# A change to a kernel

A Trainium2 kernel in raw Bass. Each change is traced through the code before it is run; then its result is given, and at the end why.

## The inputs

From the reference program:

~~~python
kernel_name = 'mk_prb_d1_jaxref_r4_ea524c'
_drawn_inputs = setup_inputs
def setup_inputs(seed: int=0):
    np.random.seed(seed)
    _w = jnp.asarray
    def _L0_attn_setup():
        import jax, jax.numpy as jnp
        import numpy as np
        B, S, D = (4, 512, 256)
        DK, DV = (256, 256)
        key = jax.random.key(seed)
        ks = jax.random.split(key, 5)
        x = jax.random.normal(ks[0], (B, S, D), dtype=jnp.float32)
        scale = 1.0 / np.sqrt(D)
        Wq = jax.random.normal(ks[1], (D, DK), dtype=jnp.float32) * scale
        Wk = jax.random.normal(ks[2], (D, DK), dtype=jnp.float32) * scale
        Wv = jax.random.normal(ks[3], (D, DV), dtype=jnp.float32) * scale
        Wo = jax.random.normal(ks[4], (DV, DV), dtype=jnp.float32) * (1.0 / np.sqrt(DV))
        return {'x': x, 'Wq': Wq, 'Wk': Wk, 'Wv': Wv, 'Wo': Wo}
    _L0_attn_in = _L0_attn_setup()
    def _L0_ffn_setup():
        import jax, jax.numpy as jnp
        import numpy as np
        D_IN, D_HID = (256, 1024)
        def _ternary(key, shape):
            return jax.random.randint(key, shape, -1, 2).astype(jnp.float32)
        def _tlin(x, w, s):
            return jnp.einsum('bsi,oi->bso', x, w) * s
        key = jax.random.key(seed)
        ks = jax.random.split(key, 12)
        inv = lambda fan: 1.0 / np.sqrt(fan).astype(np.float32)
        return {'x': jax.random.normal(ks[0], (4, 512, D_IN), dtype=jnp.float32), 'w1_w': _ternary(ks[1], (D_HID, D_IN)), 'w1_s': jax.random.uniform(ks[2], (D_HID,), dtype=jnp.float32) * inv(D_IN), 'w2_w': _ternary(ks[3], (D_HID, D_IN)), 'w2_s': jax.random.uniform(ks[4], (D_HID,), dtype=jnp.float32) * inv(D_IN), 'h1_w': _ternary(ks[5], (D_HID, D_HID)), 'h1_s': jax.random.uniform(ks[6], (D_HID,), dtype=jnp.float32) * inv(D_HID), 'h2_w': _ternary(ks[7], (D_HID, D_HID)), 'h2_s': jax.random.uniform(ks[8], (D_HID,), dtype=jnp.float32) * inv(D_HID), 'w3_w': _ternary(ks[9], (D_IN, D_HID)), 'w3_s': jax.random.uniform(ks[10], (D_IN,), dtype=jnp.float32) * inv(D_HID)}
    _L0_ffn_in = _L0_ffn_setup()
    _d = {'L0_attn_x': _L0_attn_in['x'], 'L0_attn_Wq': _L0_attn_in['Wq'], 'L0_attn_Wk': _L0_attn_in['Wk'], 'L0_attn_Wv': _L0_attn_in['Wv'], 'L0_attn_Wo': _L0_attn_in['Wo'], 'L0_ffn_w1_w': _L0_ffn_in['w1_w'], 'L0_ffn_w1_s': _L0_ffn_in['w1_s'], 'L0_ffn_w2_w': _L0_ffn_in['w2_w'], 'L0_ffn_w2_s': _L0_ffn_in['w2_s'], 'L0_ffn_h1_w': _L0_ffn_in['h1_w'], 'L0_ffn_h1_s': _L0_ffn_in['h1_s'], 'L0_ffn_h2_w': _L0_ffn_in['h2_w'], 'L0_ffn_h2_s': _L0_ffn_in['h2_s'], 'L0_ffn_w3_w': _L0_ffn_in['w3_w'], 'L0_ffn_w3_s': _L0_ffn_in['w3_s']}
    _x0 = _d['L0_attn_x']
    _d['L0_attn_x'] = jax.random.normal(jax.random.fold_in(jax.random.key(seed), 1), (2, 2048, 256), dtype=_x0.dtype)
    del _x0
    return _d
def setup_inputs(seed=0):
    import zlib
    import numpy as np
    out = dict(_drawn_inputs(seed))
    spreads = {}
    factors = {}
    for name, (base, spread) in spreads.items():
        noise = np.random.default_rng([zlib.crc32(name.encode()), seed]).standard_normal(out[name].shape)
        drawn = base * np.exp(spread * noise) if base else spread * noise
        out[name] = jnp.asarray(drawn.astype(out[name].dtype))
    for name, factor in factors.items():
        out[name] = (out[name] * factor).astype(out[name].dtype)
    return out
~~~

## The kernel

This version passes the check below. Parts that the changes do not touch are left out, as marked.

~~~python
from contextlib import ExitStack
import concourse.bass as bass
from concourse import mybir
F32 = mybir.dt.float32
F32R = mybir.dt.float32r
BF16 = mybir.dt.bfloat16
I32 = mybir.dt.int32
U32 = mybir.dt.uint32
ALU = mybir.AluOpType
ACT = mybir.ActivationFunctionType
X = mybir.AxisListType.X
P = 128
BANK = 512
B, S, D = 2, 2048, 256
HID = 1024
KD = D // P
KH = HID // P
GROUP = BANK
GROUPS = S // GROUP
TILES = S // P
PER = GROUP // P
CHUNKS = B * GROUPS
LN_EPS = 1e-5
MASKED = -3.0e38
LOW_BITS = 12
MISC_BANKS = (4, 5, 6)
OUT_BANK = 7
PT_SLOTS = 4
RES_SLOTS = 4
W1, W2, H1, H2, W3 = 0, KD * HID, 2 * KD * HID, 2 * KD * HID + KH * HID, 2 * KD * HID + 2 * KH * HID
WCOLS = W3 + KH * D
LOAD = 2048
LOADS = WCOLS // LOAD
CHECK = 512
def pieces(t):
    return t // PER + 1
def width(t, c):
    return BANK if c < t // PER else (t % PER + 1) * P
def piece(t, c=0):
    return sum(pieces(i) for i in range(t)) + c
PIECES = piece(TILES)
AHEAD = 3
def scores_at(t, c):
    return t if t < PER else c
def last_at(t, c):
    if t < PER:
        return None
    return (t - 1, c) if t > PER and c < pieces(t - 1) else (c, 0)
def scored(t):
    if t < PER - 1:
        return [t + AHEAD] if t + AHEAD < PER else []
    return [t + 1] if t + 1 < TILES else []
def transposed(t):
    if t < PER:
        return [(i, 0) for i in range(t + (t > 0), min(t + 2, PER))]
    return [(t, c) for c in range(min(2, pieces(t)))]
def misc_order():
    order = [("xT", 0, 0), ("xT", 0, 1), ("y", 0, 0), ("y", 0, 1), ("v", 0, 0), ("v", 0, 1)]
    for t in range(TILES):
        g = t // PER + 1
        order += [("pT", i, c) for i, c in transposed(t)]
        if g < GROUPS and t % PER == 2:
            order += [("xT", g, 0), ("xT", g, 1)]
        if g < GROUPS and t % PER == 3:
            order += [("y", g, 0), ("y", g, 1), ("v", g, 0), ("v", g, 1)]
        order += [("pT", t, c) for c in range(2, pieces(t))]
    return {use: n for n, use in enumerate(order)}
MISC = misc_order()
SIDE_USE, SIDE_BANK = ("v", 0, 1), S // BANK - 1
RING = [use for use in MISC if use != SIDE_USE]
assert len(RING) % len(MISC_BANKS) == 0
MISC0 = 2
A_BANK = MISC_BANKS[RING.index(("y", 0, 0)) % len(MISC_BANKS)]
def misc_bank(use):
    return SIDE_BANK if use == SIDE_USE else MISC_BANKS[RING.index(use) % len(MISC_BANKS)]
def misc_count(b, use, ahead=0):
    return b * len(MISC) + (ahead * len(MISC) + MISC0 + MISC[use] + 1)
def build(nc, x, wqT, wkT, wvT, wo, ffn_w, s1, s2, sh1, sh2, s3, out):
    xf = x.rearrange("b s d -> (b s) d")
    outf = out.rearrange("b s d -> (b s) d")
    raw_w = nc.dram_tensor("raw_w", [LOADS, P, LOAD], F32, kind="Internal").ap()
    xn_dram = nc.dram_tensor("xn_dram", [CHUNKS * P, 2 * KD * GROUP], F32, kind="Internal").ap()
    res_dram = nc.dram_tensor("res_dram", [B * S, D], F32, kind="Internal").ap()
    with ExitStack() as ctx:
        def sb(name, shape, dt):
            return ctx.enter_context(nc.sbuf_tensor(name, shape, dt))
        def sem(name):
            return ctx.enter_context(nc.semaphore(name))
        weights = sb("weights", [P, WCOLS], F32R)
        XT, VV, YT, PT = 0, 2 * KD * S, 2 * KD * S + 2 * TILES * D, 2 * KD * S + 2 * TILES * D + 2 * KD * GROUP
        REGION = PT + PT_SLOTS * 2 * BANK
# ... lines 92 to 96 left out
        CHUNK_COLS, HID_COLS = 2 * KD * GROUP, 2 * KH * GROUP
# ... lines 98 to 102 left out
        attn_w = probs[:, :].rearrange("p (w k n) -> p w k n", w=4, k=KD)
# ... lines 104 to 112 left out
        low_sum = sb("low_sum", [P, CHECK], U32)
        low_any = sb("low_any", [P, 1], F32)
        ones = sb("ones", [P, 1], F32)
        inexact = sb("inexact", [1, 1], I32)
# ... lines 117 to 132 left out
        ps = ctx.enter_context(nc.psum_tensor("ps", [P, 8, BANK], F32))
        qk_loaded = sem("qk_loaded")
        vo_loaded = sem("vo_loaded")
        consts_ready = sem("consts_ready")
# ... lines 137 to 142 left out
        moment_step = sem("moment_step")
        moments_done = sem("moments_done")
        log_done = sem("log_done")
        rstd0_done = sem("rstd0_done")
        newton_step = sem("newton_step")
        xn_ready = sem("xn_ready")
        misc_full = sem("misc_full")
        misc_hi = sem("misc_hi")
        misc_empty = sem("misc_empty")
        scores_full = sem("scores_full")
        pieces_max_done = sem("pieces_max_done")
        max_ready = sem("max_ready")
        probs_ready = sem("probs_ready")
        out_full = sem("out_full")
        norm_step = sem("norm_step")
        out_evacuated = sem("out_evacuated")
# ... lines 159 to 161 left out
        low_step = sem("low_step")
        low_ready = sem("low_ready")
        low_summed = sem("low_summed")
        inexact_ready = sem("inexact_ready")
# ... lines 166 to 176 left out
        def rows(first, n):
            return bass.ds(first, n)
        def in_range(first, most):
            return nc.s_assert_within(first, 0, most, skip_runtime_bounds_check_because="the branch leaves out the last")
        def group_rows(dram, first):
            return dram[rows(first, GROUP), :].rearrange("(r p) d -> p r d", p=P)
        @block.sync
        def _(sp):
            sp.dma_start(xs[:], group_rows(xf, 0)).then_inc(x_loaded, 16)
            for i, w in enumerate((wqT, wkT, wvT, wo)):
                sp.dma_start(attn_w[:, i], w.rearrange("(k p) n -> p k n", p=P)
                             ).then_inc(qk_loaded if i < 2 else vo_loaded, 16)
            for i, s in enumerate((s1, s2)):
                sp.dma_start(scale_in[:, i], s).then_inc(scales_loaded, 16)
            for i, s in enumerate((sh1, sh2)):
                sp.dma_start(scale_hid[:, i], s).then_inc(scales_loaded, 16)
            sp.dma_start(scale_out[:], s3.partition_broadcast(P)).then_inc(scales_loaded, 16)
            def load_res(first, t):
                sp.dma_start(res[:, t % RES_SLOTS], xf[rows(first + t * P, P), :]).then_inc(res_loaded[t % RES_SLOTS], 16)
            for t in range(RES_SLOTS - 1):
                load_res(0, t)
            def load_x(b, g, first, ahead=0):
                sp.wait_ge(misc_full, misc_count(b, ("xT", g, KD - 1), ahead))
                sp.dma_start(xs[:], group_rows(xf, first)).then_inc(x_loaded, 16)
            load_x(0, 0, GROUP)
            with sp.Fori(0, B) as b:
                def store_xn(g):
                    sp.wait_ge(misc_empty, misc_count(b, ("xT", g, 1)))
                    sp.dma_start(xn_dram[rows(b * (GROUPS * P) + g * P, P), :],
                                 xnT[:, g].rearrange("p l k n -> p (l k n)").bitcast(F32)
                                 ).then_inc(xn_stored, 16)
                for t in range(TILES):
# ... lines 209 to 212 left out
                    if t % PER == 0:
                        store_xn(g)
                    sp.wait_ge(out_evacuated, b * TILES + t + 2)
                    sp.dma_start(res_dram[rows(b * S + t * P, P), :], res[:, t % RES_SLOTS]
                                 ).then_inc(res_stored[t % RES_SLOTS], 16)
# ... lines 218 to 232 left out
            def load_res_chunk(first):
                sp.dma_start(res[:], group_rows(res_dram, first)).then_inc(res_chunk_loaded, 16)
# ... lines 235 to 237 left out
            with sp.Fori(0, CHUNKS // 2) as it:
                for u in range(2):
                    c = it * 2 + u
                    with sp.If(it < CHUNKS // 2 - 1):
                        sp.wait_ge(pre_full, c * 32 + 16)
                        sp.dma_start(chunk_x[:, u].rearrange("p l k n -> p (l k n)").bitcast(F32),
                                     xn_dram[rows(in_range(it * (2 * P) + (u + 2) * P, (CHUNKS - 1) * P), P), :]
                                     ).then_inc(chunk_loaded[u], 16)
                    sp.wait_ge(out_evacuated, c * PER + (B * TILES + 1 + PER))
                    sp.dma_start(group_rows(outf, it * (2 * GROUP) + u * GROUP), res[:]).then_inc(out_stored, 16)
                    if u == 0:
# ... lines 249 to 256 left out
        def _(pool):
            pool.memset(ident[:], 0.0).then_inc(pool_fill, 1)
            pool.memset(ident_h[:], 0.0).then_inc(pool_fill, 1)
            pool.memset(mask[:], 0.0).then_inc(pool_fill, 1)
            pool.memset(ones[:], 1.0).then_inc(consts_ready, 1)
            pool.wait_ge(pool_fill, 3)
            for i in (ident, ident_h):
                pool.affine_select(out=i[:], in_=i[:], pattern=[[-1, P]], compare_op=ALU.not_equal, fill=1.0,
                                   base=0, channel_multiplier=1).then_inc(consts_ready, 1)
            pool.affine_select(out=mask[:], in_=mask[:], pattern=[[-1, P]], compare_op=ALU.is_ge, fill=MASKED,
                               base=0, channel_multiplier=1).then_inc(consts_ready, 1)
            pool.memset(low_shift[:], 1 << (32 - LOW_BITS)).then_inc(low_step, 1)
            pool.memset(low_sum[:], 0).then_inc(low_step, 1)
            pool.wait_ge(x_loaded, 16)
            pool.wait_ge(qk_loaded, 32)
            pool.wait_ge(vo_loaded, 32)
            pool.dma_start(raw_w[0], ffn_w[0]).then_inc(raw_copied, 16)
            for n in range(LOADS):
                pool.wait_ge(raw_copied, 16 * (n + 1))
                pool.dma_start(weights[:, n * LOAD:(n + 1) * LOAD].bitcast(F32), raw_w[n]).then_inc(weights_loaded, 16)
                if n + 1 < LOADS:
                    pool.dma_start(raw_w[n + 1], ffn_w[n + 1]).then_inc(raw_copied, 16)
                pool.wait_ge(weights_loaded, 16 * (n + 1))
                with pool.Fori(0, LOAD // CHECK) as i:
                    at = i * 3 + (n * (LOAD // CHECK) * 3 + 2)
                    pool.wait_ge(low_step, at)
                    pool.tensor_tensor(low[:], weights[:, bass.ds(i * CHECK + n * LOAD, CHECK)].bitcast(U32),
                                       low_shift[:].to_broadcast([P, CHECK]), ALU.mult).then_inc(low_step, 1)
                    pool.wait_ge(low_step, at + 1)
                    pool.tensor_tensor(low[:], low[:], low_shift[:].to_broadcast([P, CHECK]), ALU.divide)\
                        .then_inc(low_step, 1)
                    pool.wait_ge(low_step, at + 2)
                    pool.tensor_tensor(low_sum[:], low_sum[:], low[:], ALU.add).then_inc(low_step, 1)
        @block.scalar
        def _(act):
            act.preload_act_table_set("natural_log_exp_and_others")
            def hi_of(b, use, dst, ahead=0):
                act.wait_ge(misc_full, misc_count(b, use, ahead))
                n = dst.shape[-1]
                act.copy(dst, ps[:, misc_bank(use), 0:n]).then_inc(misc_hi, 1)
            def hi_weights(i, bank, scale):
                act.wait_ge(misc_full, i + 1)
                act.activation(proj[:, i, 0].rearrange("p k n -> p (k n)"), ps[:, bank], ACT.Copy,
                               scale=scale).then_inc(misc_hi, 1)
            def ln_rstd(b, g):
                act.wait_ge(moments_done, b * GROUPS + g + 1)
                act.activation(log_var[:], d_var[:], ACT.Ln, scale=1.0 / D, bias=LN_EPS).then_inc(log_done, 1)
                act.wait_ge(log_done, b * GROUPS + g + 1)
                act.activation(rstd0[:], log_var[:], ACT.Exp, scale=-0.5).then_inc(rstd0_done, 1)
            def hi_xT(b, g, ahead=0):
                for k in range(KD):
                    hi_of(b, ("xT", g, k), xnT[:, g, 0, k], ahead)
            def hi_y(b, g, ahead=0):
                for m in range(KD):
                    hi_of(b, ("y", g, m), yT[:, 0, m], ahead)
            def hi_v(b, g, ahead=0):
                for h in range(2):
                    use = ("v", g, h)
                    act.wait_ge(misc_full, misc_count(b, use, ahead))
                    act.copy(val[:, g * PER + 2 * h:g * PER + 2 * h + 2, 0],
                             ps[:, misc_bank(use)].rearrange("p (t n) -> p t n", t=2)).then_inc(misc_hi, 1)
            def hi_pT(b, t, c):
                n = piece(t, c)
                if n >= PT_SLOTS:
                    act.wait_ge(out_full, b * PIECES + n - PT_SLOTS + 1)
                hi_of(b, ("pT", t, c), probsT[:, n % PT_SLOTS, 0, 0:width(t, c)])
            def exp(b, t, ahead=0):
                act.wait_ge(max_ready, b * TILES + (ahead * TILES + t + 1))
                for c in range(pieces(t)):
                    if last_at(t, c):
                        act.wait_ge(misc_full, misc_count(b, ("pT",) + last_at(t, c)))
                    n, r, at = width(t, c), t % PER, scores_at(t, c)
                    act.activation(probs[:, at * BANK:at * BANK + n], ps[:, at, 0:n], ACT.Exp,
                                   bias=neg_max[:, r:r + 1], accum_out=piece_sum[:, r, c:c + 1]
                                   ).then_inc(probs_ready, 1)
            hi_weights(0, A_BANK, float(D) ** -0.5)
            ln_rstd(0, 0)
            hi_weights(1, OUT_BANK, 1.0)
            hi_xT(0, 0)
            hi_y(0, 0)
            for t in range(AHEAD):
                exp(0, t)
            hi_v(0, 0)
            with act.Fori(0, B) as b:
                for t in range(TILES):
                    g = t // PER + 1
                    for i, c in transposed(t):
                        hi_pT(b, i, c)
                    if t % PER == 1 and g < GROUPS:
                        ln_rstd(b, g)
                    elif t % PER == 1:
                        with act.If(b < B - 1):
                            ln_rstd(b, GROUPS)
                    if g < GROUPS and t % PER == 2:
                        hi_xT(b, g)
                    if g < GROUPS and t % PER == 3:
                        hi_y(b, g)
# ... lines 354 to 358 left out
                with act.If(b < B - 1):
                    act.wait_ge(xn_stored, b * (16 * GROUPS) + 16 * GROUPS)
                    hi_xT(b, 0, 1)
                    hi_y(b, 0, 1)
                    for t in range(AHEAD):
                        exp(b, t, 1)
                    hi_v(b, 0, 1)
            act.wait_ge(scores_full, B * PIECES)
            act.wait_ge(xn_stored, B * 16 * GROUPS)
            for u in range(2):
                act.dma_start(chunk_x[:, u].rearrange("p l k n -> p (l k n)").bitcast(F32),
                              xn_dram[u * P:(u + 1) * P, :]).then_inc(chunk_loaded[u], 16)
            act.wait_ge(scales_loaded, 80)
            with act.Fori(0, CHUNKS // 2) as it:
                for u in range(2):
                    c = it * 2 + u
                    for n in range(3 * KH):
                        if n >= 4:
                            act.wait_ge(hid_ready, c * (3 * KH) + n - 3)
                        layer, j = divmod(n, KH)
                        if layer == 0:
                            act.wait_ge(pre_full, c * 32 + 2 * j + 1)
                            act.activation(act_out[:, n % 4], ps[:, 2 * (j % 2)], ACT.Silu,
                                           scale=scale_in[:, 0, j:j + 1]).then_inc(act_done, 1)
                        else:
                            act.wait_ge(pre_full, c * 32 + (2 + layer - 1) * KH + j + 1)
                            act.activation(act_out[:, n % 4], ps[:, j % 4], ACT.Gelu,
                                           scale=scale_hid[:, layer - 1, j:j + 1]).then_inc(act_done, 1)
        @block.vector
        def _(dve):
            def lo(dst, whole, hi, done):
                return dve.tensor_tensor(dst, whole, hi.bitcast(F32), ALU.subtract).then_inc(done, 1)
            def lo_weights(i, bank, scale):
                dve.wait_ge(misc_hi, i + 1)
                dve.scalar_tensor_tensor(
                    out=proj[:, i, 1].rearrange("p k n -> p (k n)"), in0=ps[:, bank], scalar=scale,
                    in1=proj[:, i, 0].rearrange("p k n -> p (k n)").bitcast(F32), op0=ALU.mult, op1=ALU.subtract
                ).then_inc(misc_empty, 1)
            def ln_moments(b, g):
                dve.wait_ge(x_loaded, b * (16 * GROUPS) + 16 * (g + 1))
                for r in range(PER):
                    last = dve.bn_stats(stats[:, r], xs[:, r])
                last.then_inc(stats_done, 1)
                at = b * (2 * GROUPS) + 2 * g
                dve.wait_ge(stats_done, b * GROUPS + g + 1)
                dve.tensor_tensor(halves[:, 0], stats[:, :, 1], stats[:, :, 4], ALU.add)
                dve.tensor_tensor(halves[:, 1], stats[:, :, 1], stats[:, :, 4], ALU.subtract)
                dve.tensor_tensor(halves[:, 2], stats[:, :, 2], stats[:, :, 5], ALU.add).then_inc(moment_step, 1)
                dve.wait_ge(moment_step, at + 1)
                dve.tensor_scalar(mean[:], halves[:, 0], 0.5, None, ALU.mult)
                dve.tensor_tensor(halves[:, 3], halves[:, 1], halves[:, 1], ALU.mult).then_inc(moment_step, 1)
                dve.wait_ge(moment_step, at + 2)
                dve.scalar_tensor_tensor(out=d_var[:], in0=halves[:, 3], scalar=D / 4, in1=halves[:, 2],
                                         op0=ALU.mult, op1=ALU.add).then_inc(moments_done, 1)
            def ln_apply(b, g):
                at = b * (3 * GROUPS) + 3 * g
                dve.wait_ge(rstd0_done, b * GROUPS + g + 1)
                dve.tensor_tensor(newton[:, 0], rstd0[:], rstd0[:], ALU.mult)
                dve.tensor_scalar(newton[:, 1], d_var[:], 1.0 / D, LN_EPS, ALU.mult, ALU.add)\
                   .then_inc(newton_step, 1)
                dve.wait_ge(newton_step, at + 1)
                dve.scalar_tensor_tensor(out=newton[:, 2], in0=newton[:, 0], scalar=-0.5, in1=newton[:, 1],
                                         op0=ALU.mult, op1=ALU.mult).then_inc(newton_step, 1)
                dve.wait_ge(newton_step, at + 2)
                dve.scalar_tensor_tensor(out=rstd[:], in0=newton[:, 2], scalar=1.5, in1=rstd0[:],
                                         op0=ALU.add, op1=ALU.mult).then_inc(newton_step, 1)
                dve.wait_ge(newton_step, at + 3)
                for r in range(PER):
                    last = dve.tensor_scalar(xs[:, r], xs[:, r], mean[:, r:r + 1], rstd[:, r:r + 1],
                                             ALU.subtract, ALU.mult)
                last.then_inc(xn_ready, 1)
            def lo_of(b, use, hi, dst, ahead):
                dve.wait_ge(misc_hi, misc_count(b, use, ahead))
                lo(dst, ps[:, misc_bank(use), 0:dst.shape[-1]], hi, misc_empty)
            def lo_xT(b, g, ahead=0):
                for k in range(KD):
                    lo_of(b, ("xT", g, k), xnT[:, g, 0, k], xnT[:, g, 1, k], ahead)
            def lo_y(b, g, ahead=0):
                for m in range(KD):
                    lo_of(b, ("y", g, m), yT[:, 0, m], yT[:, 1, m], ahead)
            def lo_v(b, g, ahead=0):
                for h in range(2):
                    use = ("v", g, h)
                    two = slice(g * PER + 2 * h, g * PER + 2 * h + 2)
                    dve.wait_ge(misc_hi, misc_count(b, use, ahead))
                    lo(val[:, two, 1], ps[:, misc_bank(use)].rearrange("p (t n) -> p t n", t=2),
                       val[:, two, 0], misc_empty)
            def lo_pT(b, t, c):
                slot, n = piece(t, c) % PT_SLOTS, width(t, c)
                lo_of(b, ("pT", t, c), probsT[:, slot, 0, 0:n], probsT[:, slot, 1, 0:n], 0)
            def row_max(b, t, ahead=0):
                n = pieces(t)
                for c in range(n):
                    dve.wait_ge(scores_full, b * PIECES + (ahead * PIECES + piece(t, c) + 1))
                    scores = ps[:, scores_at(t, c), 0:width(t, c)]
                    if n == 1:
                        dve.tensor_reduce(neg_max[:, t % PER:t % PER + 1], scores, X, ALU.max, negate=True)\
                           .then_inc(max_ready, 1)
                    else:
                        dve.tensor_reduce(piece_max[:, c:c + 1], scores, X, ALU.max)\
                           .then_inc(pieces_max_done, 1)
                if n > 1:
                    dve.wait_ge(pieces_max_done, b * (PIECES - PER) + piece(t) - PER + n)
                    dve.tensor_reduce(neg_max[:, t % PER:t % PER + 1], piece_max[:, 0:n], X, ALU.max, negate=True)\
                       .then_inc(max_ready, 1)
            def finish(b, t):
                n = pieces(t)
                at = b * (2 * TILES) + 2 * t
                dve.wait_ge(probs_ready, b * PIECES + piece(t, n))
                dve.tensor_reduce(row_sum[:], piece_sum[:, t % PER, 0:n], X, ALU.add).then_inc(norm_step, 1)
                dve.wait_ge(norm_step, at + 1)
                dve.reciprocal(row_inv[:], row_sum[:]).then_inc(norm_step, 1)
                dve.wait_ge(norm_step, at + 2)
                slot = t % RES_SLOTS
                dve.wait_ge(res_loaded[slot], b * (16 * PER) + 16 * (t // RES_SLOTS + 1))
                dve.wait_ge(out_full, b * PIECES + piece(t, n))
                dve.scalar_tensor_tensor(out=res[:, slot], in0=ps[:, OUT_BANK, 0:D], scalar=row_inv[:],
                                         in1=res[:, slot], op0=ALU.mult, op1=ALU.add).then_inc(out_evacuated, 1)
            ln_moments(0, 0)
            lo_weights(0, A_BANK, float(D) ** -0.5)
            ln_apply(0, 0)
            lo_weights(1, OUT_BANK, 1.0)
            dve.memset(row_sum[:], 1.0).then_inc(out_evacuated, 1)
            lo_xT(0, 0)
            lo_y(0, 0)
            for t in range(AHEAD):
                row_max(0, t)
            lo_v(0, 0)
            with dve.Fori(0, B) as b:
                for t in range(TILES):
                    g = t // PER + 1
                    for i, c in transposed(t):
                        lo_pT(b, i, c)
                    if g < GROUPS and t % PER == 2:
                        lo_xT(b, g)
                    if g < GROUPS and t % PER == 3:
                        lo_y(b, g)
                        lo_v(b, g)
                    for i in scored(t):
                        row_max(b, i)
                    for c in range(2, pieces(t)):
                        lo_pT(b, t, c)
                    if g < GROUPS and t % PER == 0:
                        ln_moments(b, g)
                    if g < GROUPS and t % PER == 1:
                        ln_apply(b, g)
                    if g == GROUPS and t % PER < 2:
                        with dve.If(b < B - 1):
                            (ln_moments, ln_apply)[t % PER](b, GROUPS)
                    if t == TILES - 1:
                        with dve.If(b < B - 1):
                            lo_xT(b, 0, 1)
                            lo_y(b, 0, 1)
                    finish(b, t)
                with dve.If(b < B - 1):
                    for t in range(AHEAD):
                        row_max(b, t, 1)
                    lo_v(b, 0, 1)
            dve.wait_ge(low_step, 2 + 3 * (WCOLS // CHECK))
            dve.tensor_reduce(low_any[:], low_sum[:], X, ALU.max).then_inc(low_ready, 1)
            dve.wait_ge(low_summed, 1)
            dve.tensor_scalar(inexact[:], ps[0:1, MISC_BANKS[0], 0:1], 0.0, None, ALU.is_gt).then_inc(inexact_ready, 1)
            dve.wait_ge(scales_loaded, 80)
            with dve.Fori(0, CHUNKS // 2) as it:
                for u in range(2):
                    c = it * 2 + u
                    for n in range(3 * KH):
                        layer, j = divmod(n, KH)
# ... lines 527 to 540 left out
                    for r in range(PER):
                        dve.wait_ge(ffn_full, c * PER + r + 1)
                        dve.tensor_tensor(gated[:, r % 2, 0:D], ps[:, 4 + r, 0:D], scale_out[:], ALU.mult)\
                           .then_inc(ffn_scaled, 1)
                        dve.wait_ge(ffn_scaled, c * PER + r + 1)
                        dve.tensor_tensor(res[:, r], res[:, r], gated[:, r % 2, 0:D], ALU.add)\
                           .then_inc(out_evacuated, 1)
        @block.tensor
        def _(pe):
            for loaded, bank, lhs, rhs in ((qk_loaded, A_BANK, 0, 1), (vo_loaded, OUT_BANK, 2, 3)):
                pe.wait_ge(loaded, 32)
                for m in range(KD):
                    for k in range(KD):
                        mm = pe.matmul(ps[:, bank, m * D:(m + 1) * D], attn_w[:, lhs, k, m * P:(m + 1) * P],
                                       attn_w[:, rhs, k], start=(k == 0), stop=(k == KD - 1))
                mm.then_inc(misc_full, 1)
            pe.wait_ge(consts_ready, 4)
            PARTS = ((0, 0), (0, 1), (1, 0))
            def split_product(dst, lhs, rhs, start=True, stop=True):
                for k in range(KD):
                    for n, (p, q) in enumerate(PARTS):
                        mm = pe.matmul(dst, lhs(p, k), rhs(q, k), start=start and k == 0 and n == 0,
                                       stop=stop and k == KD - 1 and n == len(PARTS) - 1)
                return mm
            def take_bank(b, use, ahead=0):
                if use == SIDE_USE:
                    if ahead:
                        pe.wait_ge(probs_ready, b * PIECES + PIECES)
                else:
                    n = RING.index(use)
                    if n >= len(MISC_BANKS):
                        pe.wait_ge(misc_empty, misc_count(b, RING[n - len(MISC_BANKS)], ahead))
                    elif ahead:
                        pe.wait_ge(misc_empty, misc_count(b, RING[n - len(MISC_BANKS)]))
                return ps[:, misc_bank(use)]
            def transpose_x(b, g, ahead=0):
                pe.wait_ge(xn_ready, b * GROUPS + (ahead * GROUPS + g + 1))
                for k in range(KD):
                    bank = take_bank(b, ("xT", g, k), ahead)
                    for r in range(PER):
                        mm = pe.transpose(bank[:, r * P:(r + 1) * P], xs[:, r, k * P:(k + 1) * P], ident[:])
                    mm.then_inc(misc_full, 1)
            def project_y(b, g, ahead=0):
                pe.wait_ge(misc_empty, misc_count(b, ("xT", g, KD - 1), ahead))
                for m in range(KD):
                    split_product(take_bank(b, ("y", g, m), ahead), lambda p, k: proj[:, 0, p, k, m * P:(m + 1) * P],
                                  lambda q, k: xnT[:, g, q, k]).then_inc(misc_full, 1)
            def project_v(b, g, ahead=0):
                for h in range(2):
                    bank = take_bank(b, ("v", g, h), ahead)
                    for i in range(2):
                        r = 2 * h + i
                        mm = split_product(bank[:, i * D:(i + 1) * D],
                                           lambda p, k: xnT[:, g, p, k, r * P:(r + 1) * P],
                                           lambda q, k: proj[:, 1, q, k])
                    mm.then_inc(misc_full, 1)
            def score(b, t, ahead=0):
                g, r = divmod(t, PER)
                if r == 0:
                    pe.wait_ge(misc_empty, misc_count(b, ("y", g, KD - 1), ahead))
                if ahead:
                    pe.wait_ge(probs_ready, b * PIECES + PIECES)
                for c in range(pieces(t)):
                    at, n = scores_at(t, c), width(t, c)
                    if last_at(t, c):
                        pe.wait_ge(probs_ready, b * PIECES + piece(*last_at(t, c)) + 1)
                    elif at == SIDE_BANK:
                        pe.wait_ge(misc_empty, misc_count(b, SIDE_USE, ahead))
                    mm = split_product(ps[:, at, 0:n], lambda p, k: yT[:, p, k, r * P:(r + 1) * P],
                                       lambda q, k: xnT[:, c, q, k, 0:n], stop=c < g)
                    if c == g:
                        mm = pe.matmul(ps[:, at, r * P:(r + 1) * P], ident_h[:], mask[:], start=False, stop=True)
                    mm.then_inc(scores_full, 1)
            def transpose_probs(b, t, c):
                pe.wait_ge(probs_ready, b * PIECES + piece(t, c) + 1)
                bank, at = take_bank(b, ("pT", t, c)), scores_at(t, c) * BANK
                for i in range(width(t, c) // P):
                    mm = pe.transpose(bank[:, i * P:(i + 1) * P],
                                      probs[:, at + i * P:at + (i + 1) * P], ident[:])
                mm.then_inc(misc_full, 1)
            def attend(b, t, c):
                if c == 0:
                    pe.wait_ge(out_evacuated, b * TILES + t + 1)
                pe.wait_ge(misc_empty, misc_count(b, ("pT", t, c)))
                slot, n = piece(t, c) % PT_SLOTS, width(t, c) // P
                for i in range(n):
                    for j, (p, q) in enumerate(PARTS):
                        mm = pe.matmul(ps[:, OUT_BANK, 0:D], probsT[:, slot, p, i * P:(i + 1) * P],
                                       val[:, c * PER + i, q], start=(c == 0 and i == 0 and j == 0),
                                       stop=(c == pieces(t) - 1 and i == n - 1 and j == len(PARTS) - 1))
                mm.then_inc(out_full, 1)
            transpose_x(0, 0)
            project_y(0, 0)
            for t in range(AHEAD):
                score(0, t)
            project_v(0, 0)
            with pe.Fori(0, B) as b:
                for t in range(TILES):
                    g, n = t // PER + 1, pieces(t)
                    for i, c in transposed(t):
                        transpose_probs(b, i, c)
                    if g < GROUPS and t % PER == 2:
# ... lines 643 to 649 left out
                        if c + 2 < n:
                            transpose_probs(b, t, c + 2)
                        attend(b, t, c)
                        if t == TILES - 1 and 0 < c < n - 1:
                            with pe.If(b < B - 1):
                                (transpose_x, project_y)[c - 1](b, 0, 1)
                with pe.If(b < B - 1):
                    for t in range(AHEAD):
                        score(b, t, 1)
                    project_v(b, 0, 1)
            pe.wait_ge(low_ready, 1)
            pe.matmul(ps[0:1, MISC_BANKS[0], 0:1], low_any[:], ones[:], start=True, stop=True).then_inc(low_summed, 1)
            pe.wait_ge(inexact_ready, 1)
            some_low = pe.value_load(inexact[0:1, 0:1])
            def feed_forward(view):
                def layer_tile(dst, at, j, src, ks, ready=None):
                    for k in range(ks):
                        if ready is not None:
                            pe.wait_ge(hid_ready, ready + k + 1)
                        for p in range(2):
                            mm = pe.matmul(dst, view(weights[:, at + k * HID + j * P:at + k * HID + (j + 1) * P]),
                                           view(src(p, k)), start=(k == 0 and p == 0),
                                           stop=(k == ks - 1 and p == 1))
                    mm.then_inc(pre_full, 1)
                with pe.Fori(0, CHUNKS // 2) as it:
                    for u in range(2):
                        c = it * 2 + u
                        pe.wait_ge(chunk_loaded[u], it * 16 + 16)
                        for j in range(KH):
                            if j >= 2:
                                pe.wait_ge(gate_done, c * KH + j - 1)
                            for i, at in enumerate((W1, W2)):
                                layer_tile(ps[:, 2 * (j % 2) + i], at, j, lambda p, k: chunk_x[:, u, p, k], KD)
                        for layer, at in ((1, H1), (2, H2)):
                            src = hidden[(u + layer + 1) % 2]
                            for j in range(KH):
                                if layer == 1 and j < 4:
                                    pe.wait_ge(gate_done, c * KH + KH - 1 + j // 2)
                                else:
                                    pe.wait_ge(act_done, c * (3 * KH) + layer * KH + j - 3)
                                layer_tile(ps[:, j % 4], at, j, lambda p, k: src[:, k, p], KH,
                                           c * (3 * KH) + (layer - 1) * KH if j == 0 else None)
                        src = hidden[u]
                        pe.wait_ge(out_evacuated, c * PER + (B * TILES + 1))
                        for k in range(KH):
                            pe.wait_ge(hid_ready, c * (3 * KH) + 2 * KH + k + 1)
                            for r in range(PER):
                                for p in range(2):
                                    mm = pe.matmul(ps[:, 4 + r, 0:D], view(src[:, k, p, r * P:(r + 1) * P]),
                                                   view(weights[:, W3 + k * D:W3 + (k + 1) * D]),
                                                   start=(k == 0 and p == 0), stop=(k == KH - 1 and p == 1))
                                if k == KH - 1:
                                    mm.then_inc(ffn_full, 1)
            with pe.If(some_low == 0):
                feed_forward(lambda a: a)
            with pe.Else():
                feed_forward(lambda a: a.bitcast(F32))
_FFN_W = ("L0_ffn_w1_w", "L0_ffn_w2_w", "L0_ffn_h1_w", "L0_ffn_h2_w", "L0_ffn_w3_w")
_SCALES = ("L0_ffn_w1_s", "L0_ffn_w2_s", "L0_ffn_h1_s", "L0_ffn_h2_s")
def kernel(**inputs):
# ... lines 710 to 723 left out
    args = [nc.dram_tensor(n, a.shape, mybir.dt.from_np(a.dtype), kind="ExternalInput").ap() for n, a in arrays.items()]
    out = nc.dram_tensor("out_0", (B, S, D), F32, kind="ExternalOutput").ap()
# ... lines 726 to 729 left out
~~~

## The check

Each version is built for the chip and then run in the instruction-level simulator with its race detector on. The run must end, and the outputs must be finite and agree with the reference within bounds. A version can fail by a data race, a semaphore race, a deadlock, NaN or inf, wrong values, a read of memory that it has not written, or a refusal by the build. The simulator fills memory that was never written with NaN and refuses most reads of bytes that still belong to an earlier tile.

## Change 1, to the kernel above

~~~diff
--- before.py
+++ after.py
@@ -66,15 +66,14 @@
         order += [("pT", t, c) for c in range(2, pieces(t))]
     return {use: n for n, use in enumerate(order)}
 MISC = misc_order()
-SIDE_USE, SIDE_BANK = ("v", 0, 1), S // BANK - 1
+SIDE_USE = ("v", 0, 1)
 RING = [use for use in MISC if use != SIDE_USE]
 assert len(RING) % len(MISC_BANKS) == 0
-MISC0 = 2
 A_BANK = MISC_BANKS[RING.index(("y", 0, 0)) % len(MISC_BANKS)]
 def misc_bank(use):
-    return SIDE_BANK if use == SIDE_USE else MISC_BANKS[RING.index(use) % len(MISC_BANKS)]
+    return OUT_BANK if use == SIDE_USE else MISC_BANKS[RING.index(use) % len(MISC_BANKS)]
 def misc_count(b, use, ahead=0):
-    return b * len(MISC) + (ahead * len(MISC) + MISC0 + MISC[use] + 1)
+    return b * len(MISC) + (ahead * len(MISC) + MISC[use] + 1)
 def build(nc, x, wqT, wkT, wvT, wo, ffn_w, s1, s2, sh1, sh2, s3, out):
     xf = x.rearrange("b s d -> (b s) d")
     outf = out.rearrange("b s d -> (b s) d")
@@ -146,6 +145,9 @@
         rstd0_done = sem("rstd0_done")
         newton_step = sem("newton_step")
         xn_ready = sem("xn_ready")
+        proj_full = sem("proj_full")
+        proj_hi = sem("proj_hi")
+        proj_ready = sem("proj_ready")
         misc_full = sem("misc_full")
         misc_hi = sem("misc_hi")
         misc_empty = sem("misc_empty")
@@ -183,9 +185,8 @@
         @block.sync
         def _(sp):
             sp.dma_start(xs[:], group_rows(xf, 0)).then_inc(x_loaded, 16)
-            for i, w in enumerate((wqT, wkT, wvT, wo)):
-                sp.dma_start(attn_w[:, i], w.rearrange("(k p) n -> p k n", p=P)
-                             ).then_inc(qk_loaded if i < 2 else vo_loaded, 16)
+            for i, w in ((2, wvT), (3, wo)):
+                sp.dma_start(attn_w[:, i], w.rearrange("(k p) n -> p k n", p=P)).then_inc(vo_loaded, 16)
             for i, s in enumerate((s1, s2)):
                 sp.dma_start(scale_in[:, i], s).then_inc(scales_loaded, 16)
             for i, s in enumerate((sh1, sh2)):
@@ -289,15 +290,17 @@
                     pool.tensor_tensor(low_sum[:], low_sum[:], low[:], ALU.add).then_inc(low_step, 1)
         @block.scalar
         def _(act):
+            for i, w in enumerate((wqT, wkT)):
+                act.dma_start(attn_w[:, i], w.rearrange("(k p) n -> p k n", p=P)).then_inc(qk_loaded, 16)
             act.preload_act_table_set("natural_log_exp_and_others")
             def hi_of(b, use, dst, ahead=0):
                 act.wait_ge(misc_full, misc_count(b, use, ahead))
                 n = dst.shape[-1]
                 act.copy(dst, ps[:, misc_bank(use), 0:n]).then_inc(misc_hi, 1)
             def hi_weights(i, bank, scale):
-                act.wait_ge(misc_full, i + 1)
+                act.wait_ge(proj_full, i + 1)
                 act.activation(proj[:, i, 0].rearrange("p k n -> p (k n)"), ps[:, bank], ACT.Copy,
-                               scale=scale).then_inc(misc_hi, 1)
+                               scale=scale).then_inc(proj_hi, 1)
             def ln_rstd(b, g):
                 act.wait_ge(moments_done, b * GROUPS + g + 1)
                 act.activation(log_var[:], d_var[:], ACT.Ln, scale=1.0 / D, bias=LN_EPS).then_inc(log_done, 1)
@@ -329,22 +332,23 @@
                     act.activation(probs[:, at * BANK:at * BANK + n], ps[:, at, 0:n], ACT.Exp,
                                    bias=neg_max[:, r:r + 1], accum_out=piece_sum[:, r, c:c + 1]
                                    ).then_inc(probs_ready, 1)
+            ln_rstd(0, 0)
             hi_weights(0, A_BANK, float(D) ** -0.5)
-            ln_rstd(0, 0)
+            hi_xT(0, 0)
             hi_weights(1, OUT_BANK, 1.0)
-            hi_xT(0, 0)
             hi_y(0, 0)
             for t in range(AHEAD):
                 exp(0, t)
+            ln_rstd(0, 1)
             hi_v(0, 0)
             with act.Fori(0, B) as b:
                 for t in range(TILES):
                     g = t // PER + 1
                     for i, c in transposed(t):
                         hi_pT(b, i, c)
-                    if t % PER == 1 and g < GROUPS:
+                    if t % PER == 1 and 1 < g < GROUPS:
                         ln_rstd(b, g)
-                    elif t % PER == 1:
+                    if t % PER == 1 and g == GROUPS:
                         with act.If(b < B - 1):
                             ln_rstd(b, GROUPS)
                     if g < GROUPS and t % PER == 2:
@@ -362,6 +366,7 @@
                     hi_y(b, 0, 1)
                     for t in range(AHEAD):
                         exp(b, t, 1)
+                    ln_rstd(b, GROUPS + 1)
                     hi_v(b, 0, 1)
             act.wait_ge(scores_full, B * PIECES)
             act.wait_ge(xn_stored, B * 16 * GROUPS)
@@ -389,11 +394,11 @@
             def lo(dst, whole, hi, done):
                 return dve.tensor_tensor(dst, whole, hi.bitcast(F32), ALU.subtract).then_inc(done, 1)
             def lo_weights(i, bank, scale):
-                dve.wait_ge(misc_hi, i + 1)
+                dve.wait_ge(proj_hi, i + 1)
                 dve.scalar_tensor_tensor(
                     out=proj[:, i, 1].rearrange("p k n -> p (k n)"), in0=ps[:, bank], scalar=scale,
                     in1=proj[:, i, 0].rearrange("p k n -> p (k n)").bitcast(F32), op0=ALU.mult, op1=ALU.subtract
-                ).then_inc(misc_empty, 1)
+                ).then_inc(proj_ready, 1)
             def ln_moments(b, g):
                 dve.wait_ge(x_loaded, b * (16 * GROUPS) + 16 * (g + 1))
                 for r in range(PER):
@@ -475,14 +480,15 @@
                 dve.scalar_tensor_tensor(out=res[:, slot], in0=ps[:, OUT_BANK, 0:D], scalar=row_inv[:],
                                          in1=res[:, slot], op0=ALU.mult, op1=ALU.add).then_inc(out_evacuated, 1)
             ln_moments(0, 0)
+            ln_apply(0, 0)
             lo_weights(0, A_BANK, float(D) ** -0.5)
-            ln_apply(0, 0)
+            lo_xT(0, 0)
             lo_weights(1, OUT_BANK, 1.0)
             dve.memset(row_sum[:], 1.0).then_inc(out_evacuated, 1)
-            lo_xT(0, 0)
             lo_y(0, 0)
             for t in range(AHEAD):
                 row_max(0, t)
+            ln_moments(0, 1)
             lo_v(0, 0)
             with dve.Fori(0, B) as b:
                 for t in range(TILES):
@@ -498,26 +504,33 @@
                         row_max(b, i)
                     for c in range(2, pieces(t)):
                         lo_pT(b, t, c)
-                    if g < GROUPS and t % PER == 0:
+                    if t % PER == 0 and 1 < g < GROUPS:
                         ln_moments(b, g)
-                    if g < GROUPS and t % PER == 1:
+                    if t % PER == 1 and 1 < g < GROUPS:
                         ln_apply(b, g)
                     if g == GROUPS and t % PER < 2:
                         with dve.If(b < B - 1):
                             (ln_moments, ln_apply)[t % PER](b, GROUPS)
+                    if t == TILES - 2:
+                        with dve.If(b > B - 2):
+                            dve.wait_ge(low_step, 2 + 3 * (WCOLS // CHECK))
+                            dve.tensor_reduce(low_any[:], low_sum[:], X, ALU.max).then_inc(low_ready, 1)
                     if t == TILES - 1:
                         with dve.If(b < B - 1):
                             lo_xT(b, 0, 1)
                             lo_y(b, 0, 1)
+                        with dve.Else():
+                            dve.wait_ge(low_summed, 1)
+                            dve.tensor_scalar(inexact[:], ps[0:1, 0, 0:1], 0.0, None, ALU.is_gt)\
+                               .then_inc(inexact_ready, 1)
                     finish(b, t)
+                    if t == 0:
+                        ln_apply(b, 1)
                 with dve.If(b < B - 1):
                     for t in range(AHEAD):
                         row_max(b, t, 1)
+                    ln_moments(b, GROUPS + 1)
                     lo_v(b, 0, 1)
-            dve.wait_ge(low_step, 2 + 3 * (WCOLS // CHECK))
-            dve.tensor_reduce(low_any[:], low_sum[:], X, ALU.max).then_inc(low_ready, 1)
-            dve.wait_ge(low_summed, 1)
-            dve.tensor_scalar(inexact[:], ps[0:1, MISC_BANKS[0], 0:1], 0.0, None, ALU.is_gt).then_inc(inexact_ready, 1)
             dve.wait_ge(scales_loaded, 80)
             with dve.Fori(0, CHUNKS // 2) as it:
                 for u in range(2):
@@ -547,14 +560,6 @@
                            .then_inc(out_evacuated, 1)
         @block.tensor
         def _(pe):
-            for loaded, bank, lhs, rhs in ((qk_loaded, A_BANK, 0, 1), (vo_loaded, OUT_BANK, 2, 3)):
-                pe.wait_ge(loaded, 32)
-                for m in range(KD):
-                    for k in range(KD):
-                        mm = pe.matmul(ps[:, bank, m * D:(m + 1) * D], attn_w[:, lhs, k, m * P:(m + 1) * P],
-                                       attn_w[:, rhs, k], start=(k == 0), stop=(k == KD - 1))
-                mm.then_inc(misc_full, 1)
-            pe.wait_ge(consts_ready, 4)
             PARTS = ((0, 0), (0, 1), (1, 0))
             def split_product(dst, lhs, rhs, start=True, stop=True):
                 for k in range(KD):
@@ -564,8 +569,7 @@
                 return mm
             def take_bank(b, use, ahead=0):
                 if use == SIDE_USE:
-                    if ahead:
-                        pe.wait_ge(probs_ready, b * PIECES + PIECES)
+                    pe.wait_ge(out_evacuated, b * TILES + (ahead * TILES + 1))
                 else:
                     n = RING.index(use)
                     if n >= len(MISC_BANKS):
@@ -604,8 +608,6 @@
                     at, n = scores_at(t, c), width(t, c)
                     if last_at(t, c):
                         pe.wait_ge(probs_ready, b * PIECES + piece(*last_at(t, c)) + 1)
-                    elif at == SIDE_BANK:
-                        pe.wait_ge(misc_empty, misc_count(b, SIDE_USE, ahead))
                     mm = split_product(ps[:, at, 0:n], lambda p, k: yT[:, p, k, r * P:(r + 1) * P],
                                        lambda q, k: xnT[:, c, q, k, 0:n], stop=c < g)
                     if c == g:
@@ -629,10 +631,22 @@
                                        val[:, c * PER + i, q], start=(c == 0 and i == 0 and j == 0),
                                        stop=(c == pieces(t) - 1 and i == n - 1 and j == len(PARTS) - 1))
                 mm.then_inc(out_full, 1)
+            def multiply_weights(loaded, bank, lhs, rhs):
+                pe.wait_ge(loaded, 32)
+                for m in range(KD):
+                    for k in range(KD):
+                        mm = pe.matmul(ps[:, bank, m * D:(m + 1) * D], attn_w[:, lhs, k, m * P:(m + 1) * P],
+                                       attn_w[:, rhs, k], start=(k == 0), stop=(k == KD - 1))
+                mm.then_inc(proj_full, 1)
+            multiply_weights(qk_loaded, A_BANK, 0, 1)
+            pe.wait_ge(consts_ready, 4)
             transpose_x(0, 0)
+            multiply_weights(vo_loaded, OUT_BANK, 2, 3)
+            pe.wait_ge(proj_ready, 1)
             project_y(0, 0)
             for t in range(AHEAD):
                 score(0, t)
+            pe.wait_ge(proj_ready, 2)
             project_v(0, 0)
             with pe.Fori(0, B) as b:
                 for t in range(TILES):
@@ -653,12 +667,15 @@
                         if t == TILES - 1 and 0 < c < n - 1:
                             with pe.If(b < B - 1):
                                 (transpose_x, project_y)[c - 1](b, 0, 1)
+                            if c == n - 2:
+                                with pe.Else():
+                                    pe.wait_ge(low_ready, 1)
+                                    pe.matmul(ps[0:1, 0, 0:1], low_any[:], ones[:], start=True, stop=True)\
+                                      .then_inc(low_summed, 1)
                 with pe.If(b < B - 1):
                     for t in range(AHEAD):
                         score(b, t, 1)
                     project_v(b, 0, 1)
-            pe.wait_ge(low_ready, 1)
-            pe.matmul(ps[0:1, MISC_BANKS[0], 0:1], low_any[:], ones[:], start=True, stop=True).then_inc(low_summed, 1)
             pe.wait_ge(inexact_ready, 1)
             some_low = pe.value_load(inexact[0:1, 0:1])
             def feed_forward(view):
~~~

### Trace

**Step 1. Hunks in order.**
- Constants: `SIDE_BANK` (3) and `MISC0` go; the second half of ("v",0) moves to `OUT_BANK` (7); `misc_count` drops by 2.
- New semaphores `proj_full`, `proj_hi`, `proj_ready`.
- SP loads only wvT and wo; ACT queues wqT and wkT on `qk_loaded`.
- `hi_weights` and `lo_weights` use the new semaphores.
- ACT and DVE prologues are reordered: `xT` comes before the second weight product.
- Group 1 LayerNorm moves: moments and rstd before `hi_v`/`lo_v`, `ln_apply(b, 1)` after `finish(b, 0)`, and a `GROUPS + 1` form at the batch end.
- The exactness check moves into the last batch: `low_any` at t=14, matmul and `inexact` at t=15, bank 0 instead of 4.
- PE: `multiply_weights` is interleaved; `take_bank` waits on `out_evacuated` for the side use; the bank 3 wait in `score` goes.
- Lines 209-212, 218-232, 354-358 and 643-649, and the region aliases, are left out.

**Step 2. Do the misc counts still match?** The two weight products previously gave one increment each to `misc_full`, `misc_hi` and `misc_empty`; all six now go to proj semaphores. PE then produces xT0, xT1, y0, y1, v0, v1 as counts 1 to 6, and ACT and DVE consume in that order. pT(0,0) is 7. The ahead uses add `len(MISC)`. SP's `load_x(0, 0, GROUP)` waits for `misc_full` 2, the second transpose. The removal of 2 is consistent in all printed users.

**Step 3. Are the weight products ordered?** `A_BANK` is ring index 2, bank 6. PE writes bank 6, then transposes into 4 and 5, then writes bank 7. ACT does rstd, hi_weights(0) at `proj_full` 1, hi_xT, hi_weights(1) at 2; DVE mirrors it with `proj_hi`. `project_y` reuses bank 6 only after `proj_ready` 1, which also follows both halves of `proj[:, 0]`. `project_v` follows `proj_ready` 2. No cycle appears: rstd needs only `ln_moments`, and transposes need only `ln_apply(0, 0)`, the `qk_loaded` loads and Pool's `consts_ready`, none needing PE.

**Step 4. Does probs overwrite weights still being read?** `attn_w` is a view of `probs`; index 2 starts at column 1024, where `exp(0, 2)` writes. ACT has passed `proj_full` 2 in hi_weights(1) before any `exp`. That count comes from the last weight matmul, and the Trainium skill's TensorE page states that matmuls complete in program order. `qk_loaded` still reaches 32 through two 16s, and Pool's waits are unaffected.

**Step 5. Is bank 7 free for v(0,1)?** First trip: `out_evacuated` 1 comes from the memset, after lo_weights(1); `proj_ready` 2 directly covers that read in any case. Ahead in batch 0: the wait is 0 + 16 + 1 = 17, raised by `finish(0, 15)`, the last reader. The next writer of bank 7 is `attend(b, 0, 0)`. Its `out_evacuated` wait alone, 1 for b=0, would not cover v(0,1). It also waits for `misc_empty` at pT(0,0), count 7, and DVE subtracts v(0,1) as count 6 first; that subtraction follows ACT's copy through `misc_hi`. This closes both readers.

**Step 6. Is bank 3 still safe without its wait?** Within batch 0 its first writer is score t=3, as nothing else uses it now. In batch 1, PE waited `probs_ready` PIECES in `score(b, t, 1)` before reaching t=3, so the previous t=15 reads are finished. Closed.

**Step 7. Group 1 LayerNorm.** `ln_moments(0, 1)` waits `x_loaded` 32. The load waits for the group 0 transposes, so `xs` is not replaced early. `d_var` and `mean` from group 0 were consumed by `ln_apply(0, 0)` earlier on DVE, and ACT's read of `d_var` preceded `rstd0_done` 1. ACT writes `rstd0` for group 1 after `moments_done` 2, issued after DVE's waited Newton steps. Nothing rewrites `d_var` until `ln_moments(b, 2)` at t=4, after `ln_apply(b, 1)` at t=0. `transpose_x(b, 1)` needs `xn_ready` b·4+2, raised there.

Batch end, b=0: `GROUPS + 1` is 5, so `x_loaded` 96, `stats_done` 6, `moment_step` from 10, `moments_done` 6. Batch 1 group 1 would ask 64+32=96, 4+2=6 and 8+2=10, so the counts agree. The load itself is in omitted SP lines; its visible condition, `misc_full` of the ahead transpose, arises at PE t=15, before DVE needs it. The order there cannot be confirmed from printed lines.

ACT's new conditions cover g=2, 3 and the guarded g=4 once each; DVE's likewise.

**Step 8. Does the moved exactness check deadlock?** In batch 1, DVE at t=14 waits for `low_step`, which Pool raises independently; its inputs are loads only. PE at t=15, c=2 has done attends 0 to 2 and waits `low_ready`, raised by DVE at t=14. DVE performs lo_pT for pieces 0 to 3 before waiting `low_summed`; PE issued all four transposes by c=1, and ACT's slot wait for piece 39 needs `out_full` 36 in that batch, from t=14's pieces or earlier. PE then gives `low_summed`, attends piece 3, and `finish` proceeds. No cycle. Batch 0 takes the other branches: `b > B - 2` is false and each `Else` pairs with `b < B - 1`.

**Step 9. Is bank 0 free for the small matmul?** Its last scores are piece (15,0). PE passed `probs_ready` for all four t=15 pieces in `transpose_probs`, and each exp follows the DVE maxima through `max_ready`. No later score exists in batch 1. Its `start=True` clears bits in bank 0 only, so the open group in bank 7 survives. DVE's read is ordered before feed-forward writes by `inexact_ready`. `low_any` is written before `low_ready`; `ones` is covered by `consts_ready` 4.

**Step 10. Feed-forward may now begin before `finish(1, 15)`. Does that expose anything?** Banks 1 to 3 were released by the same `probs_ready` waits. Banks 4 to 7 wait for `out_evacuated` 33. ACT's `act_out` writes follow `pre_full`, hence all PE reads of probs and probsT. DVE's writes to `hidden` and `gated` follow finish in program order. `finish` reads only small statistics, `res` and bank 7; `act_out`'s exact alias is omitted, but no printed line overlaps these.

**Step 11. Weighing.** Every traced suspicion closes. The riskiest new access is v(0,1) in bank 7, closed by `pe.wait_ge(out_evacuated, b * TILES + (ahead * TILES + 1))` before it and the pT(0,0) `misc_empty` wait after it. Residual doubt lies in the omitted SP lines and aliases. The forecast is a pass.

Verdict before the run: it passes the check (chance of passing: 89 in 100).

### Result

The version passed the check.

## Why change 1 passed

A near version failed with a data race:

~~~text
PsumBankConflict: PSUM bank conflict (core 0): DVE READ(ps) and the earlier PE WRITE(ps) both use PSUM bank 7, partitions 0-31, and nothing orders them: the earlier instruction is PE instruction #1897 and engine DVE is only synchronized with PE instructions through #1896.
Prior Instruction I-4508 :  PE Matmult wait:S[low_ready]>=1 out=[dt.float32@ps_set+3840:[[4096, 1], [1, 1]]] in=[dt.float32@ones_set:[[1, 128], [1, 1]], dt.float32@low_any_set:[[1, 128], [1, 1]]] start_tensor_calc=True stop_tensor_calc=True tile_size=(128, 32) tile_position=(0, 0)  update:S[low_summed]++1
[cut]
~~~

From that version to this one:

~~~diff
--- before.py
+++ after.py
@@ -522,5 +522,5 @@
                         with dve.Else():
                             dve.wait_ge(low_summed, 1)
-                            dve.tensor_scalar(inexact[:], ps[0:1, OUT_BANK, D:D + 1], 0.0, None, ALU.is_gt)\
+                            dve.tensor_scalar(inexact[:], ps[0:1, 0, 0:1], 0.0, None, ALU.is_gt)\
                                .then_inc(inexact_ready, 1)
                     finish(b, t)
@@ -668,9 +668,9 @@
                             with pe.If(b < B - 1):
                                 (transpose_x, project_y)[c - 1](b, 0, 1)
-                        if t == TILES - 2 and c == n - 1:
-                            with pe.If(b > B - 2):
-                                pe.wait_ge(low_ready, 1)
-                                pe.matmul(ps[0:1, OUT_BANK, D:D + 1], low_any[:], ones[:], start=True, stop=True)\
-                                  .then_inc(low_summed, 1)
+                            if c == n - 2:
+                                with pe.Else():
+                                    pe.wait_ge(low_ready, 1)
+                                    pe.matmul(ps[0:1, 0, 0:1], low_any[:], ones[:], start=True, stop=True)\
+                                      .then_inc(low_summed, 1)
                 with pe.If(b < B - 1):
                     for t in range(AHEAD):
~~~

The tightest place is the moved exactness matmul: it must write a PSUM bank that no engine is still reading.

In the near version it wrote `ps[0:1, OUT_BANK, D:D + 1]` just after the last `attend` of `t == TILES - 2`. In that same trip DVE raises `low_ready` and then runs `finish`, which reads `ps[:, OUT_BANK, 0:D]` after waiting, of PE's semaphores, only for the `out_full` of that `attend`. The message fits: DVE is synchronized with PE through #1896, the writer is #1897, and both use bank 7. The pair is printed except for the DVE instruction, which is likely that `finish`. The columns differ, but the bank decides. That rule is in the message, and the Trainium skill's PSUM page agrees: disjoint columns of one bank and quadrant still collide.

Here the target is `ps[0:1, 0, 0:1]`, at `t == TILES - 1` with c=2. PE has by then passed `pe.wait_ge(probs_ready, b * PIECES + piece(t, c) + 1)` for all four pieces, so ACT's exponentials, and the DVE maxima before them, have finished with bank 0. No later score in the last batch writes it. DVE reads it after `low_summed`, and `pe.wait_ge(inexact_ready, 1)` holds back the feed-forward writes.

On a chip. No chip run of this version is shown, and a pass in the simulator leaves that open.

The trace in hindsight. The forecast was right. Step 9 decided it: bank 0 is free after the `probs_ready` waits, and `inexact_ready` guards its reuse. Step 8 shows that the new waits form no cycle: piece 39 needs `out_full` 36 in its batch, which t=14 supplies. Recounted, the 96, 6, 10 and 6 of step 7, the 17 of step 5 and the 33 of step 10 hold. 

Step 11 names v(0,1) in bank 7 as riskiest; the near version instead failed on the exactness matmul, which step 9 had closed. Steps 7 and 10 left doubts about unprinted SP loads and aliases; the pass settles these for the simulator only.

To carry over. When a small matmul is moved into a loop, check its PSUM bank and quadrant, not its columns: every other engine's read of that bank and quadrant must be ordered either before the write or after it, and a reader released by an earlier matmul's semaphore is not ordered by that semaphore with a matmul issued after it.
